# A change to a kernel

A Trainium2 kernel in raw Bass. Each change is traced through the code before it is run; then its result is given, and at the end why.

## The inputs

From the reference program:

~~~python
kernel_name = 'mk_decoder_postln_d1_seqx_r4_c12c78'
~~~

The reference program's inputs, by name, type and shape:

~~~text
x: float32 [16, 112, 256]
ctx_768: float32 [16, 375, 192]
L0_attn_Wq: float32 [256, 256]
L0_attn_Wk: float32 [256, 256]
L0_attn_Wv: float32 [256, 256]
L0_attn_Wfc: float32 [256, 256]
L0_attn_bfc: float32 [256]
L0_attn_gamma: float32 [256]
L0_attn_beta: float32 [256]
L0_xattn_Wq: float32 [256, 256]
L0_xattn_bq: float32 [256]
L0_xattn_Wk: float32 [192, 256]
L0_xattn_bk: float32 [256]
L0_xattn_Wv: float32 [192, 256]
L0_xattn_bv: float32 [256]
L0_xattn_Wo: float32 [256, 256]
L0_xattn_bo: float32 [256]
L0_ffn_w_gate: float32 [704, 256]
L0_ffn_w_up: float32 [704, 256]
L0_ffn_w_down: float32 [256, 704]
~~~

## The kernel

This version passes the check below. Parts that the changes do not touch are left out, as marked.

~~~python
from contextlib import ExitStack
import concourse.bass as bass
from concourse import mybir
F32 = mybir.dt.float32
BF16 = mybir.dt.bfloat16
U32 = mybir.dt.uint32
I32 = mybir.dt.int32
ALU = mybir.AluOpType
ACT = mybir.ActivationFunctionType
X = mybir.AxisListType.X
B, N, D = 16, 112, 256
NK, DC = 375, 192
H, HD = 16, 16
FF, BLK = 704, 16
KC, KP = 3, 125
DK = D // 128
CK = DC // 2
WP, WJ = 88, 8
FT = [(c * 128, min(128, FF - c * 128)) for c in range((FF + 127) // 128)]
TERMS = [(0, 3), (1, 2), (2, 1)]
ROWS = 16 * sum(n for _, n in TERMS)
SHIFT = 3
CLAMP = 10000.0
# ... lines 24 to 29 stand in the diff
FFN_LOOPED = B - 6
def exists(it, s):
    return not isinstance(it, int) or 0 <= s < B
def seq(it, s):
# ... lines 34 to 36 left out
class Steps:
    def __init__(self, base=0):
        self.base, self.n = base, 0
    def next(self):
        self.n += 1
        return self.base + self.n
def decoder_layer(nc, x, ctx_in, Wq, Wk, Wv, Wfc, bfc, gamma, beta, xWq, xbq, xWk, xbk, xWv, xbv, xWo, xbo,
                  w_gate, w_up, w_down, out):
    ctx = ExitStack()
    with ctx:
# ... lines 47 to 49 left out
        def sem(name, credit=0):
            made = ctx.enter_context(nc.semaphore(name))
            if credit:
                credited.append((made, credit))
            return made
        def two(name, credit=0):
            return [sem(f"{name}{p}", credit) for p in range(2)]
        ident = sb("ident", [128, 128])
# ... lines 58 to 60 left out
        heads = sb("heads", [N, B, D])
# ... lines 62 to 64 left out
        xwq, xwo = (sb(n, [128, DK, D]) for n in ("xwq", "xwo"))
        xwk, xwv = (sb(n, [CK, 2, D]) for n in ("xwk", "xwv"))
        bfc_b, gamma_b, beta_b, bo_b = (sb(n, [N, D]) for n in ("bfc_b", "gamma_b", "beta_b", "bo_b"))
        bv_b = sb("bv_b", [KP, D])
        bqT, bkT, bvT = (sb(n, [128, DK]) for n in ("bqT", "bkT", "bvT"))
        wgT, wuT = sb("wgT", [128, DK, FF]), sb("wuT", [128, DK, FF])
        wdT = sb("wdT", [128, len(FT), D])
        causal = sb("causal", [N, N])
        mhalf = sb("mhalf", [128, 1])
        clampc = sb("clampc", [N, 1])
        arena = sb("arena", [128, 12288])
        place = [0]
        def carve(words):
# ... lines 78 to 87 stand in the diff
        prob = [carve(KC * 4 * N).rearrange("p (c n) -> p c n", c=KC) for _ in range(4)]
        place[0] = 0
        hat = [carve(FF) for _ in range(2)]
        hq = [carve(FF) for _ in range(2)]
        fh = [[carve(FF) for _ in range(2)] for _ in range(2)]
        fx = [[carve(D) for _ in range(2)] for _ in range(2)]
        hqT = [carve(len(FT) * N).rearrange("p (c n) -> p c n", n=N) for _ in range(2)]
        att = [carve(D) for _ in range(2)]
        attT = [carve(DK * N).rearrange("p (k n) -> p k n", n=N) for _ in range(2)]
        xq = [carve(D) for _ in range(2)]
        xqT = [carve(DK * N).rearrange("p (k n) -> p k n", n=N) for _ in range(2)]
        yo = [carve(D) for _ in range(2)]
        place[0] = 0
        xs, hs, vs, x1s = ([carve(D)[0:N] for _ in range(4)] for _ in range(4))
        xsT, hT = ([carve(DK * N).rearrange("p (k n) -> p k n", n=N) for _ in range(4)] for _ in range(2))
        qkT = [carve(2 * DK * N).rearrange("p (k n) -> p k n", n=N) for _ in range(4)]
# ... lines 104 to 109 stand in the diff
        rstd = [sb(f"rstd{p}", [N, 2]) for p in range(2)]
        mvy, rstdy = ([sb(f"{n}{p}", [N, 2]) for p in range(2)] for n in ("mvy", "rstdy"))
        cx = [sb(f"cx{p}", [KP, KC, DC]) for p in range(2)]
        cxsum = [sb(f"cxsum{p}", [CK, 2]) for p in range(2)]
        cxT = [sb(f"cxT{p}", [CK, 2, NK]) for p in range(2)]
        parts_flat = [sb(f"parts{p}", [128, 3 * DK * (NK + N)], BF16) for p in range(2)]
        parts = [t[:].rearrange("p (t m k) -> p t m k", t=3, m=DK) for t in parts_flat]
        by_head = [t[:, 0:2 * DK * D].bitcast(F32) for t in parts_flat]
# ... lines 118 to 127 left out
        scale = [sb(f"scale{p}", [128, 2 * 128]) for p in range(2)]
# ... lines 129 to 132 left out
        k_dram = nc.dram_tensor("k_parts", [2, 3, 2, HD, H // 2, NK], BF16).ap()
        q_dram = nc.dram_tensor("q_parts", [2, 3, 2, HD, H // 2, N], BF16).ap()
        floor_dram = nc.dram_tensor("floor_rows", [2, H * N], F32).ap()
        ps = ctx.enter_context(nc.psum_tensor("ps", [128, 8 * 512], F32))
        bank = [ps[:, i * 512:(i + 1) * 512] for i in range(8)]
        self_w, cross_w, ffn_w = sem("self_w"), sem("cross_w"), sem("ffn_w")
        consts = sem("consts")
# ... lines 140 to 146 stand in the diff
        qk_ps, qk_ok, v_ps, v_ok, bfc_ok = sem("qk_ps"), sem("qk_ok"), sem("v_ps"), sem("v_ok"), sem("bfc_ok")
        s_ps, s_masked, s_max, p_ok, pT_ps, pT_ok = (sem(n) for n in ("s_ps", "s_masked", "s_max", "p_ok", "pT_ps", "pT_ok"))
        pv_ps, h_sum, hvar_ok, hroot_ok = (sem(n) for n in ("pv_ps", "h_sum", "hvar_ok", "hroot_ok"))
        h_ok, hT_ps, hT_ok, fc_ps = sem("h_ok"), sem("hT_ps"), sem("hT_ok"), sem("fc_ps")
        x1_sum, x1var_ok, x1root_ok = (sem(n) for n in ("x1_sum", "x1var_ok", "x1root_ok"))
        x1_ok, x1T_ps, x1T_ok = sem("x1_ok"), sem("x1T_ps"), sem("x1T_ok")
        c_in, cT_ps, cT_ok = two("c_in"), sem("cT_ps"), sem("cT_ok")
        k_ps, k_hi, k_rest = sem("k_ps"), sem("k_hi"), sem("k_rest")
        vx_ps, vx_ok, q_ps, q_hi, q_rest = sem("vx_ps"), sem("vx_ok"), sem("q_ps"), sem("q_hi"), sem("q_rest")
        vm_ps, vm_ok = sem("vm_ps"), sem("vm_ok")
        split_ok = sem("split_ok")
        to_dram = [two("to_dram_low"), two("to_dram_high")]
        stacked = [two("stacked_low"), two("stacked_high")]
        sx_ps, sx_max = sem("sx_ps"), sem("sx_max", 3)
        neg_ok, mparts_ok, floor_ok = sem("neg_ok"), sem("mparts_ok"), sem("floor_ok")
        mT_ps, mT_ok = sem("mT_ps"), sem("mT_ok")
        mrow_in, floor_out, floor_in = two("mrow_in", 16), two("floor_out", 16), two("floor_in")
        st_ps, exp_ok, clip_ok = sem("st_ps"), sem("exp_ok", 2), sem("clip_ok")
        prob_free = sem("prob_free", 4)
        oT_ok, o_ps, heads_ok = sem("oT_ok", 1), sem("o_ps"), sem("heads_ok")
        nan_cnt, nan_ps, nan_ok = sem("nan_cnt"), sem("nan_ps"), sem("nan_ok")
        bo_ok = sem("bo_ok")
        att_ok, aT_ps, aT_cp, aT_ok = sem("att_ok"), sem("aT_ps"), sem("aT_cp"), sem("aT_ok")
        wo_ps, x2_sum, x2_ok = sem("wo_ps"), sem("x2_sum"), sem("x2_ok")
        xgrid_ok, xq_ok, xqT_ps, xqT_ok = sem("xgrid_ok"), sem("xq_ok"), sem("xqT_ps"), sem("xqT_ok")
        gate_ps, up_ps, silu_ok, hidden_ok = sem("gate_ps"), sem("up_ps"), sem("silu_ok"), sem("hidden_ok")
        hgrid_ok, hq_ok, hqT_ps, hqT_ok = sem("hgrid_ok"), sem("hq_ok"), sem("hqT_ps"), sem("hqT_ok")
        dn_ps, y_sum, y_ok = sem("dn_ps"), sem("y_sum"), sem("y_ok")
        y_out = two("y_out", 16)
        xvar_ok, xroot_ok, yvar_ok, yroot_ok = sem("xvar_ok"), sem("xroot_ok"), sem("yvar_ok"), sem("yroot_ok")
        block = ctx.enter_context(nc.Block())
        @block.sync
        def _(sp):
            def rows_of(w):
                return w.rearrange("(k p) n -> p k n", p=128)
            sp.dma_start(wq[:], rows_of(Wq)).then_inc(self_w, 16)
            sp.dma_start(wk[:], rows_of(Wk)).then_inc(self_w, 16)
            sp.dma_start(wv[:], rows_of(Wv)).then_inc(self_w, 16)
            sp.dma_start(wfc[:], rows_of(Wfc)).then_inc(self_w, 16)
# ... lines 186 to 194 stand in the diff
            sp.dma_start(xwv[:], xWv.rearrange("(k p) n -> p k n", p=CK)).then_inc(cross_w, 16)
            sp.dma_start(bo_b[:], xbo.partition_broadcast(N)).then_inc(cross_w, 16)
            sp.dma_start(bv_b[:], xbv.partition_broadcast(KP)).then_inc(cross_w, 16)
            for k in range(DK):
                sp.dma_start(bqT[:, k:k + 1], xbq[k * 128:(k + 1) * 128].rearrange("(h d) -> d h", d=HD), allow_slow_non_contiguous=True).then_inc(cross_w, 16)
# ... lines 200 to 208 stand in the diff
                    sp.wait_ge(x1_sum, b - 3)
                    sp.sem_inc(waits_met, 1)
                    sp.dma_start(xs[q], x[b]).then_inc(x_in[q], 16)
            def context(b, u, p):
                sp.dma_start(cx[p][:], ctx_in[b].rearrange("(p c) d -> p c d", c=KC)).then_inc(c_in[p], 16)
            def parts_out(b, u, p, half, first=False):
                sp.wait_ge(split_ok, 4 * b + 3 + half)
                sp.sem_inc(waits_met, 1)
                if not first:
                    sp.wait_ge(stacked[half][p], 16 * 6 * u)
                    sp.sem_inc(waits_met, 1)
                for to, of in ((k_dram, parts[p][:, :, half, 0:NK]), (q_dram, parts[p][:, :, half, NK:NK + N])):
                    sp.dma_start(to[p, :, half].rearrange("t d h k -> (d h) t k"), of).then_inc(to_dram[half][p], 16)
            def stacks_in(b, u, p, half, first=False):
                sp.wait_ge(to_dram[half][p], 32 * (u + 1))
                sp.sem_inc(waits_met, 1)
                if not first:
                    sp.wait_ge(exp_ok, GROUPS * (b - 2) + GROUPS // 2 * (half + 1) + 2)
                    sp.sem_inc(waits_met, 1)
                lo, hi, row = half * H // 2, (half + 1) * H // 2, 0
                for part, times in TERMS:
                    keys_of = k_dram[p, part, half].rearrange("d h k -> d (h k)").unsqueeze(0).broadcast_to([times, HD, H // 2 * NK])
# ... lines 231 to 234 left out
            def rows_in(b, u, p):
                sp.wait_ge(mT_ok, b + 1)
                sp.sem_inc(waits_met, 1)
# ... lines 238 to 240 left out
            def floor_rows(b, u, p, first=False):
                sp.wait_ge(floor_out[p], 16 * (u + 1) + 16)
                sp.sem_inc(waits_met, 1)
                if not first:
                    sp.wait_ge(clip_ok, 4 * b)
                    sp.sem_inc(waits_met, 1)
                sp.dma_start(floor_b[:], floor_dram[p].partition_broadcast(KP)).then_inc(floor_in[p], 16)
            def cross_step(it, s):
# ... lines 249 to 253 left out
                if not static or s + 4 < B:
                    sp.wait_ge(cT_ps, 2 * (it * 2 + s + 3))
                    sp.sem_inc(waits_met, 1)
# ... lines 257 to 285 left out
            with sp.Fori(0, B // 2) as it:
                for p in range(2):
                    b = it * 2 + p
                    sp.wait_ge(y_ok, b + 1)
                    sp.sem_inc(waits_met, 1)
# ... lines 291 to 293 left out
            sp.sem_inc(waits_met, 1)
        @block.tensor
        def _(pe):
            def mm(o, l, r, start=True, stop=True):
                return nc.tensor.matmul(o, l, r, start=start, stop=stop)
# ... lines 299 to 324 stand in the diff
                if exists(it, s + 3):
                    b, u, q = a
                    pe.wait_ge(x_in[q], 16 * (u + 1))
                    if not isinstance(it, int) or s > 0:
                        pe.wait_ge(x1T_ok, b - 3)
                    for k in range(DK):
                        last = turn(bank[0][:, k * N:(k + 1) * N], xs[q][:, k * 128:(k + 1) * 128], ident[0:N, 0:N])
                    last.then_inc(xT_ps, 1)
                if exists(it, s + 2):
                    b, u, q = c
                    pe.wait_ge(qk_ok, b + 1)
                    if not isinstance(it, int) or b > 0:
# ... lines 337 to 340 left out
                if exists(it, s + 1):
# ... lines 342 to 344 left out
                    if not isinstance(it, int) or b > 0:
                        pe.wait_ge(h_sum, b)
                    mm(bank[5][0:N, 0:D], prT[q], vs[q]).then_inc(pv_ps, 1)
                if exists(it, s):
                    b, u, q = e
                    pe.wait_ge(hT_ok, b + 1)
                    if not isinstance(it, int) or b > 0:
# ... lines 352 to 366 left out
                if exists(it, s + 2):
                    b, u, q = c
                    pe.wait_ge(p_ok, b + 1)
                    turn(bank[4][0:N, 0:N], pr[q], ident[0:N, 0:N]).then_inc(pT_ps, 1)
# ... lines 371 to 399 left out
            pe.wait_ge(cross_w, 16 * 11)
            pe.wait_ge(scaled, 9)
# ... lines 402 to 450 left out
            def turn_maxima(b, u, p, first=False):
# ... lines 452 to 455 left out
                pe.sem_inc(waits_met, 1)
                turn(bank[7][0:3 * H, 0:N // 2].bitcast(BF16), mparts[p][:].rearrange("q t h -> q (t h)"), identb[0:N, 0:N])
                turn(bank[7][0:H, 256:256 + N], floor[p][:], ident[0:N, 0:N]).then_inc(mT_ps, 1)
            def heads_of(b, u, p, i):
                pe.wait_ge(clip_ok, 4 * b + i + 1)
                if i == 0:
                    pe.wait_ge(oT_ok, b + 1)
                    pe.wait_ge(vm_ok, min(b + 3, B) if isinstance(b, int) else b + 3)
# ... lines 464 to 553 left out
            for s in range(3):
# ... lines 555 to 570 left out
                if s:
                    pe.wait_ge(vm_ok, s)
                mean_value(1, None, s)
                if s == 0:
# ... lines 575 to 580 stand in the diff
            for h in range(3):
                scores(*seq(0, 1), h)
            cross_step(0, 0)
            with pe.Fori(0, LOOPED // 2) as it:
# ... lines 585 to 594 left out
            def turn_att(b, u, p, first=False):
# ... lines 596 to 598 left out
                for k in range(DK):
                    last = turn(bank[0][:, k * N:(k + 1) * N], att[p][0:N, k * 128:(k + 1) * 128], ident[0:N, 0:N])
# ... lines 601 to 626 left out
            def down(b, u, p, first=False):
# ... lines 628 to 630 left out
                for c, (o, m) in enumerate(FT):
                    last = mm(bank[1][0:N, D:2 * D], hqT[p][0:m, c, :], wdT[0:m, c, :], start=(c == 0), stop=(c == len(FT) - 1))
                last.then_inc(dn_ps, 1)
            def ffn_step(it, s):
# ... lines 635 to 638 left out
                if exists(it, s - 1):
                    down(*seq(it, s - 1), first=isinstance(it, int) and s == 1)
# ... lines 641 to 649 left out
                    ffn_step(it, s)
            for s in range(FFN_LOOPED + 2, B + 1):
                ffn_step(0, s)
        @block.scalar
# ... lines 654 to 670 stand in the diff
                    act.wait_ge(xT_ps, b + 1)
                    copy(xsT[q], bank[0][:, 0:DK * N].rearrange("p (k n) -> p k n", n=N)).then_inc(xT_ok, 1)
                if exists(it, s + 2):
                    b, u, q = seq4(it, s + 2)
# ... lines 675 to 677 left out
                    copy(prT[q], bank[4][0:N, 0:N]).then_inc(pT_ok, 1)
                if exists(it, s + 3):
                    b, u, q = seq4(it, s + 3)
                    act.wait_ge(v_ps, b + 1)
                    copy(vs[q], bank[2][0:N, 0:D]).then_inc(v_ok, 1)
                if exists(it, s + 1):
                    b, u, q = seq4(it, s + 1)
                    act.wait_ge(hT_ps, b + 1)
                    copy(hT[q], bank[6][:, 0:DK * N].rearrange("p (k n) -> p k n", n=N)).then_inc(hT_ok, 1)
                if exists(it, s):
                    b, u, q = seq4(it, s)
                    act.wait_ge(x1T_ps, b + 1)
                    copy(x1T[:, :, bass.ds(b * N, N)], bank[0][:, DK * N:2 * DK * N].rearrange("p (k n) -> p k n", n=N)).then_inc(x1T_ok, 1)
# ... lines 691 to 697 left out
            act.wait_ge(cross_w, 16 * 11)
            act.wait_ge(scaled, 9)
            def context_turned(b, u, p, k):
                act.wait_ge(cT_ps, 2 * b + k + 1)
                nc.scalar.activation(cxT[p][:, k, :], bank[3][0:CK, 0:NK], ACT.Identity, accum_out=cxsum[p][:, k:k + 1]).then_inc(cT_ok, 1)
            def queries_high(b, u, p, first=False):
                act.wait_ge(q_ps, b + 1)
                act.wait_ge(vx_ok, 1 if first else 2 * b - 1)
                for m in range(DK):
                    nc.scalar.activation(parts[p][:, 0, m, NK:NK + N], bank[3][:, D + m * N:D + (m + 1) * N], ACT.Identity,
                                         bias=bqT[:, m:m + 1]).then_inc(q_hi, 1)
# ... lines 709 to 722 left out
            def rows_of_maxima(b, u, p):
# ... lines 724 to 727 left out
                copy(floorT[p][:], bank[7][0:H, 256:256 + N]).then_inc(mT_ok, 1)
            def weights(b, u, p, g):
# ... lines 730 to 733 left out
                nc.scalar.activation(prob[i][0:KP, c, :], bank[4 + g % 2][0:KP, 0:4 * N], ACT.Exp,
                                     accum_out=wsum[:, bass.ds(b * GROUPS + g, 1)]).then_inc(exp_ok, 1)
            def heads_sum(b, u, p):
                act.wait_ge(prob_free, 4 * (b + 1) + 4)
                copy(oT[p][:], bank[6][:, 0:4 * N].rearrange("p (i n) -> p i n", n=N)).then_inc(oT_ok, 1)
# ... lines 739 to 771 left out
            for s in range(3):
                context_turned(*seq(0, s), 0)
                context_turned(*seq(0, s), 1)
                if s < 2:
                    keys_high(*seq(0, s), 0, first=True)
# ... lines 777 to 782 stand in the diff
            with act.Fori(0, LOOPED // 2) as it:
                for s in range(1, 3):
                    cross_step(it, s)
            for s in range(LOOPED + 1, B):
# ... lines 787 to 790 left out
            def ffn_step(it, s):
                if exists(it, s - 1):
                    b, u, p = seq(it, s - 1)
                    act.wait_ge(hqT_ps, b + 1)
                    copy(hqT[p][:, 0:4, :], bank[6][:, 0:4 * N].rearrange("p (c n) -> p c n", n=N))
                    copy(hqT[p][:, 4, :], bank[7][:, 0:N])
                    copy(hqT[p][0:64, 5, :], bank[7][0:64, N:2 * N]).then_inc(hqT_ok, 1)
                if exists(it, s + 2):
                    b, u, p = seq(it, s + 2)
                    act.wait_ge(aT_ps, b + 1)
                    copy(attT[p], bank[0][:, 0:DK * N].rearrange("p (k n) -> p k n", n=N)).then_inc(aT_cp, 1)
                if exists(it, s + 3):
                    b, u, p = seq(it, s + 3)
                    copy(att[p][0:N], heads[:, bass.ds(b, 1), :].rearrange("q b d -> q (b d)")).then_inc(att_ok, 1)
                if exists(it, s + 1):
                    b, u, p = seq(it, s + 1)
                    act.wait_ge(xqT_ps, b + 1)
                    copy(xqT[p], bank[1][:, 0:DK * N].rearrange("p (k n) -> p k n", n=N)).then_inc(xqT_ok, 1)
                    act.wait_ge(gate_ps, b + 1)
                    for u in range(2):
                        last = nc.scalar.activation(hat[p][0:N, u * FF // 2:(u + 1) * FF // 2], bank[2 + u][0:N, 0:FF // 2], ACT.Silu)
# ... lines 812 to 815 left out
                for s in range(2, 4):
                    ffn_step(it, s)
            for s in range(FFN_LOOPED + 2, B + 1):
                ffn_step(0, s)
# ... lines 820 to 887 stand in the diff
                    b, u, q = seq4(it, s)
# ... lines 889 to 908 stand in the diff
                    nc.vector.tensor_scalar(x1[:, b, :], x1s[q], mv_x[q][:, 0:1], rstd_x[q][:, 1:2], ALU.subtract, ALU.mult).then_inc(dve_step, 1)
                    dve.wait_ge(dve_step, steps.next())
# ... lines 911 to 916 stand in the diff
                steps = Steps(it * SS + base)
                for s in range(1, 5):
                    self_step(it, s)
            assert steps.n == SS, steps.n
# ... lines 921 to 928 left out
            def values(b, u, p, chunks, first=False, queries_of=None):
# ... lines 930 to 935 left out
                for n, c in enumerate(chunks):
                    last = nc.vector.tensor_tensor(vx[p][:, c, :, 0:HD], bank[3][0:KP, n * D:(n + 1) * D].rearrange("p (h d) -> p h d", d=HD),
                                                   bv_b[:].rearrange("p (h d) -> p h d", d=HD), ALU.add)
                last.then_inc(vx_ok, 1)
            def queries_rest(b, u, p):
                dve.wait_ge(q_hi, DK * (b + 1))
                for m in range(DK):
                    last = nc.vector.scalar_tensor_tensor(out=rest[p][:, m, NK:NK + N], in0=bank[3][:, D + m * N:D + (m + 1) * N], scalar=bqT[:, m:m + 1],
                                                          in1=parts[p][:, 0, m, NK:NK + N], op0=ALU.add, op1=ALU.subtract)
                last.then_inc(q_rest, 1)
            def keys_rest(b, u, p, m, first=False):
# ... lines 947 to 949 left out
                nc.vector.scalar_tensor_tensor(out=rest[p][:, m, 0:NK], in0=bank[3][:, 0:NK], scalar=bkT[:, m:m + 1],
                                               in1=parts[p][:, 0, m, 0:NK], op0=ALU.add, op1=ALU.subtract).then_inc(k_rest, 1)
            def maxima(b, u, p, *hs):
                for h in hs:
                    dve.wait_ge(sx_ps, H * b + h + 1)
                    nc.vector.tensor_reduce(nmx[p][:, H + h:H + h + 1], bank[h % 3][0:N, 0:NK], X, ALU.max, negate=True).then_inc(sx_max, 1)
            def shifts(b, u, p):
# ... lines 957 to 960 left out
                dve.wait_ge(dve_step, steps.next())
                nc.vector.tensor_tensor(nmx[p][:, H:2 * H], nmx[p][:, 0:H], mparts[p][:, 0, :], ALU.subtract).then_inc(dve_step, 1)
                dve.wait_ge(dve_step, steps.next())
                nc.vector.tensor_copy(mparts[p][:, 1, :], nmx[p][:, H:2 * H]).then_inc(dve_step, 1)
                dve.wait_ge(dve_step, steps.next())
                nc.vector.tensor_tensor(mparts[p][:, 2, :], nmx[p][:, H:2 * H], mparts[p][:, 1, :], ALU.subtract).then_inc(mparts_ok, 1)
# ... lines 967 to 972 left out
            def heads_out(b, u, p):
                dve.wait_ge(o_ps, b + 1)
                o4 = bank[7][0:N, :].rearrange("q (h e) -> q h e", e=32)
                nc.vector.reciprocal(rden[p][:], o4[:, :, HD]).then_inc(dve_step, 1)
                dve.wait_ge(dve_step, steps.next())
                nc.vector.tensor_tensor(heads[:, bass.ds(b, 1), :].rearrange("q b (h d) -> q (b h) d", d=HD), o4[:, :, 0:HD],
                                        rden[p][:].unsqueeze(2).broadcast_to([N, H, HD]), ALU.mult).then_inc(heads_ok, 1)
# ... lines 980 to 1044 left out
            nc.vector.tensor_reduce(flag[:, B * GROUPS:B * GROUPS + 1], bank[0][:, 0:B * GROUPS], X, ALU.max).then_inc(dve_step, 1)
            dve.wait_ge(dve_step, steps.next())
# ... lines 1047 to 1052 left out
            def ffn_step(it, s):
                if exists(it, s + 1):
                    b, u, p = seq(it, s + 1)
                    nb = D // BLK
                    grid(steps, N, of_row(b), scale[p][0:N, 0:nb], scale[p][0:N, nb:2 * nb], fx[p][0][0:N], fx[p][1][0:N]).then_inc(xgrid_ok, 1)
                if exists(it, s + 2):
                    b, u, p = seq(it, s + 2)
                    nc.vector.tensor_copy(vmean[p][:, :, :], vmeanT[:, :, bass.ds(b, 1)]).then_inc(dve_step, 1)
                    dve.wait_ge(dve_step, steps.next())
                    dve.wait_ge(aT_cp, b + 1)
                    dve.sem_inc(waits_met, 1)
# ... lines 1064 to 1067 left out
                if exists(it, s):
                    b, u, p = seq(it, s)
                    nb = FF // BLK
                    lo = 2 * D // BLK
                    grid(steps, N, hat[p][0:N], scale[p][0:N, lo:lo + nb], scale[p][0:N, lo + nb:lo + 2 * nb], fh[p][0][0:N], fh[p][1][0:N]).then_inc(hgrid_ok, 1)
                if exists(it, s + 2):
                    b, u, p = seq(it, s + 2)
                    dve.wait_ge(wo_ps, b + 1)
                    nc.vector.tensor_tensor(of_row(b), bank[0][0:N, DK * N:DK * N + D], of_row(b), ALU.add).then_inc(x2_sum, 1)
                    dve.wait_ge(x2_sum, b + 1)
                    dve.sem_inc(waits_met, 1)
                    centre(steps, st6[p], mv[p], of_row(b)).then_inc(xvar_ok, 1)
                if exists(it, s - 1):
# ... lines 1081 to 1085 left out
                    nc.vector.tensor_tensor(yo[p][0:N], bank[1][0:N, D:2 * D], of_row(b), ALU.add).then_inc(y_sum, 1)
                    dve.wait_ge(y_sum, b + 1)
                    centre(steps, st6[p], mvy[p], yo[p][0:N]).then_inc(yvar_ok, 1)
                if exists(it, s + 2):
                    b, u, p = seq(it, s + 2)
                    dve.wait_ge(xroot_ok, b + 1)
                    nc.vector.tensor_scalar(of_row(b), of_row(b), mv[p][:, 0:1], rstd[p][:, 1:2], ALU.subtract, ALU.mult).then_inc(x2_ok, 1)
# ... lines 1093 to 1100 left out
                if exists(it, s - 1):
                    b, u, p = seq(it, s - 1)
                    dve.wait_ge(yroot_ok, b + 1)
                    nc.vector.tensor_scalar(yo[p][0:N], yo[p][0:N], mvy[p][:, 0:1], rstdy[p][:, 1:2], ALU.subtract, ALU.mult).then_inc(y_ok, 1)
                if exists(it, s + 2):
                    dve.wait_ge(x2_ok, it * 2 + s + 3)
                if exists(it, s + 1):
                    dve.wait_ge(hidden_ok, it * 2 + s + 2)
                    dve.sem_inc(waits_met, 1)
# ... lines 1110 to 1122 left out
        def _(pool):
            for free, credit in credited:
                pool.sem_inc(free, credit)
            steps = Steps()
            for t in (ident, identb, causal):
                nc.gpsimd.memset(t[:], 0.0).then_inc(pool_step, 1)
                pool.wait_ge(pool_step, steps.next())
            for t in (ident, identb):
                nc.gpsimd.affine_select(out=t[:], in_=t[:], compare_op=ALU.not_equal, fill=1.0, base=0, pattern=[[-1, 128]], channel_multiplier=1).then_inc(pool_step, 1)
                pool.wait_ge(pool_step, steps.next())
            nc.gpsimd.affine_select(out=causal[:], in_=causal[:], compare_op=ALU.is_ge, fill=-3e38, base=0, pattern=[[-1, N]], channel_multiplier=1).then_inc(pool_step, 1)
            pool.wait_ge(pool_step, steps.next())
            nc.gpsimd.memset(mhalf[:], -0.5).then_inc(pool_step, 1)
            pool.wait_ge(pool_step, steps.next())
            nc.gpsimd.memset(clampc[:], -CLAMP).then_inc(pool_step, 1)
            pool.wait_ge(pool_step, steps.next())
            nc.gpsimd.memset(ones[:], 1.0).then_inc(pool_step, 1)
            pool.wait_ge(pool_step, steps.next())
            for p in range(2):
                nc.gpsimd.memset(vx[p][:], 0.0).then_inc(pool_step, 1)
                pool.wait_ge(pool_step, steps.next())
                nc.gpsimd.memset(vx[p][:, :, :, HD:HD + 1], 1.0).then_inc(pool_step, 1)
                pool.wait_ge(pool_step, steps.next())
            nc.gpsimd.memset(flag[:, B * GROUPS:], 0.0).then_inc(consts, 1)
            base = steps.n
            def root(steps, mean_var, to):
                pool.sem_inc(waits_met, 1)
                nc.gpsimd.tensor_scalar(to[:, 0:1], mean_var[:, 1:2], EPS, None, ALU.add).then_inc(pool_step, 1)
                pool.wait_ge(pool_step, steps.next())
                return nc.gpsimd.tensor_tensor(to[:, 1:2], to[:, 0:1], mhalf[0:N, :], ALU.pow)
            pool.wait_ge(self_w, 16 * 7)
            def self_step(it, s):
# ... lines 1155 to 1162 left out
                if exists(it, s + 3):
                    b, u, q = seq4(it, s + 3)
                    pool.wait_ge(xT_ps, b + 1)
                    pool.sem_inc(waits_met, 1)
                    nc.gpsimd.tensor_tensor(xs[q], xs[q], bfc_b[:], ALU.add).then_inc(bfc_ok, 1)
# ... lines 1168 to 1179 left out
            def split(b, u, p, first=False):
                if not first:
                    for half in range(2):
                        pool.wait_ge(to_dram[half][p], 32 * u)
                        pool.sem_inc(waits_met, 1)
                for lo, hi, m in ((0, NK, 0), (NK, NK + N, 0), (NK, NK + N, 1), (0, NK, 1)):
# ... lines 1186 to 1189 left out
                    pool.sem_inc(waits_met, 1)
                    nc.gpsimd.tensor_copy(parts[p][:, 1, m, lo:hi], rest[p][:, m, lo:hi]).then_inc(pool_step, 1)
                    pool.wait_ge(pool_step, steps.next())
                    nc.gpsimd.tensor_tensor(parts[p][:, 2, m, lo:hi], rest[p][:, m, lo:hi], parts[p][:, 1, m, lo:hi], ALU.subtract).then_inc(split_ok, 1)
# ... lines 1194 to 1196 left out
            pool.wait_ge(cross_w, 16 * 11)
            nc.gpsimd.tensor_tensor(x1[:], x1[:], bo_b[:].unsqueeze(1).broadcast_to([N, B, D]), ALU.add).then_inc(bo_ok, 1)
# ... lines 1199 to 1205 left out
            def rescale(grid_ok, b, values, scales, to):
                pool.wait_ge(grid_ok, b + 1)
                pool.sem_inc(waits_met, 1)
                blocks = lambda a: a.rearrange("p (b e) -> p b e", e=BLK)
                nb = values.free_size() // BLK
# ... lines 1211 to 1261 left out
~~~

## The check

Each version is built for the chip and then run in the instruction-level simulator with its race detector on. The run must end, and the outputs must be finite and agree with the reference within bounds. A version can fail by a data race, a semaphore race, a deadlock, NaN or inf, wrong values, a read of memory that it has not written, or a refusal by the build. The simulator fills memory that was never written with NaN and refuses most reads of bytes that still belong to an earlier tile.

## Change 1, to the kernel above

~~~diff
--- before.py
+++ after.py
@@ -24,6 +24,8 @@
 EPS = 1e-5
 GROUPS = 4 * KC
 ROUNDER = 1.5 * 2.0 ** 22
+W_STEPS, W_CHUNKS = 10, B
+FREE = (0, 1, 2, 4, 5, 7)
 TWO_ONES = 1.0 + 0x3F80 * 2.0 ** -23
 LOOPED = B - 6
 SELF_LOOPED = B - 4
@@ -78,10 +80,6 @@
             place[0] += words
             assert place[0] <= 12288
             return arena[:, place[0] - words:place[0]]
-        raw_g = carve(WJ * D).rearrange("p (j k) -> p j k", k=D)
-        raw_u = carve(WJ * D).rearrange("p (j k) -> p j k", k=D)
-        raw_d = carve(2 * FF).rearrange("p (j k) -> p j k", k=FF)
-        tmp = [carve(WJ * D) for _ in range(3)]
         place[0] = 0
         kst_words = [carve(H * NK // 2) for _ in range(2)]
         kst = [w.bitcast(BF16).rearrange("p (h k) -> p h k", k=NK) for w in kst_words]
@@ -104,6 +102,10 @@
         sc, pr, prT = ([carve(N)[0:N] for _ in range(4)] for _ in range(3))
         row, st_h, st_x = ([carve(6)[0:N] for _ in range(4)] for _ in range(3))
         mv_h, rstd_h, mv_x, rstd_x = ([carve(2)[0:N] for _ in range(4)] for _ in range(4))
+        raw_gu = heads[0:WP].rearrange("p b d -> p (b d)")
+        raw_d_words = carve(2 * FF)
+        raw_d = raw_d_words.rearrange("p (j k) -> p j k", k=FF)
+        tmp = [carve(FF) for _ in range(2)]
         rest = [sb(f"rest{p}", [128, DK, NK + N]) for p in range(2)]
         st6 = [sb(f"st6{p}", [N, 6]) for p in range(2)]
         mv = [sb(f"mv{p}", [N, 2]) for p in range(2)]
@@ -140,7 +142,7 @@
         waits_met = sem("waits_met")
         dve_step = sem("dve_step")
         pool_step = sem("pool_step")
-        w_quant, w_turned, w_kept = sem("w_quant"), sem("w_turned"), sem("w_kept")
+        w_step, w_turned, w_kept = sem("w_step"), sem("w_turned"), sem("w_kept")
         scaled = sem("scaled")
         stacks_one = sem("stacks_one")
         x_in, xT_ps, xT_ok = [sem(f"x_in{i}") for i in range(4)], sem("xT_ps"), sem("xT_ok")
@@ -186,9 +188,8 @@
             sp.dma_start(bfc_b[:], bfc.partition_broadcast(N)).then_inc(self_w, 16)
             sp.dma_start(gamma_b[:], gamma.partition_broadcast(N)).then_inc(self_w, 16)
             sp.dma_start(beta_b[:], beta.partition_broadcast(N)).then_inc(self_w, 16)
-            sp.dma_start(raw_g[0:WP], w_gate.rearrange("(j p) k -> p j k", p=WP)).then_inc(ffn_w, 16)
-            sp.dma_start(raw_u[0:WP], w_up.rearrange("(j p) k -> p j k", p=WP)).then_inc(ffn_w, 16)
-            sp.dma_start(raw_d, w_down.rearrange("(j p) k -> p j k", p=128)).then_inc(ffn_w, 16)
+            for b in range(4):
+                sp.dma_start(xs[b], x[b]).then_inc(x_in[b], 16)
             sp.dma_start(by_head[0].rearrange("p (k n) -> p k n", k=DK), rows_of(xWq)).then_inc(cross_w, 16)
             sp.dma_start(xwo[:], rows_of(xWo)).then_inc(cross_w, 16)
             sp.dma_start(by_head[1][0:CK].rearrange("p (k n) -> p k n", k=2), xWk.rearrange("(k p) n -> p k n", p=CK)).then_inc(cross_w, 16)
@@ -200,9 +201,9 @@
             sp.dma_start(bvT[:], xbv.rearrange("(k p) -> p k", p=128), allow_slow_non_contiguous=True).then_inc(cross_w, 16)
             for k in range(DK):
                 sp.dma_start(bkT[:, k:k + 1], xbk[k * 128:(k + 1) * 128].rearrange("(h d) -> d h", d=HD), allow_slow_non_contiguous=True).then_inc(cross_w, 16)
-            sp.wait_ge(w_kept, 14)
-            for b in range(4):
-                sp.dma_start(xs[b], x[b]).then_inc(x_in[b], 16)
+            for w, of in enumerate((w_gate, w_up)):
+                sp.dma_start(raw_gu[:, w * WJ * D:(w + 1) * WJ * D].rearrange("p (j k) -> p j k", k=D), of.rearrange("(j p) k -> p j k", p=WP)).then_inc(ffn_w, 16)
+            sp.dma_start(raw_d, w_down.rearrange("(j p) k -> p j k", p=128)).then_inc(ffn_w, 16)
             with sp.Fori(0, B // 4 - 1) as it:
                 for s in range(4, 8):
                     b, u, q = seq4(it, s)
@@ -299,26 +300,6 @@
             def turn(o, i, idt):
                 return nc.tensor.transpose(o, i, idt)
             pe.wait_ge(consts, 1)
-            n = 0
-            for w, raw in enumerate((raw_g, raw_u)):
-                pe.wait_ge(w_quant, w + 1)
-                for k in range(DK):
-                    for jh in range(2):
-                        if n >= 8:
-                            pe.wait_ge(w_kept, n - 7)
-                        for j in range(4):
-                            last = turn(bank[n % 8][:, j * WP:(j + 1) * WP], raw[0:WP, jh * 4 + j, k * 128:(k + 1) * 128], ident[0:WP, 0:WP])
-                        last.then_inc(w_turned, 1)
-                        n += 1
-            pe.wait_ge(w_quant, 3)
-            for c, (o, m) in enumerate(FT):
-                if n >= 8:
-                    pe.wait_ge(w_kept, n - 7)
-                for j in range(2):
-                    last = turn(bank[n % 8][0:m, j * 128:(j + 1) * 128], raw_d[:, j, o:o + m], ident[:, :])
-                last.then_inc(w_turned, 1)
-                n += 1
-            pe.wait_ge(w_kept, 14)
             pe.wait_ge(self_w, 16 * 7)
             def self_step(it, s):
                 a, c, d, e = (seq4(it, s + n) for n in (3, 2, 1, 0))
@@ -575,6 +556,25 @@
                     keys_gone(s, 1)
                     values(*seq(0, 0), (0, 1))
                     pe.wait_ge(vx_ok, 2)
+            pe.wait_ge(w_step, W_STEPS * W_CHUNKS)
+            n = 0
+            for w in range(2):
+                raw = raw_gu[:, w * WJ * D:(w + 1) * WJ * D].rearrange("p (j k) -> p j k", k=D)
+                for k in range(DK):
+                    for jh in range(2):
+                        if n >= 6:
+                            pe.wait_ge(w_kept, n - 5)
+                        for j in range(4):
+                            last = turn(bank[FREE[n % 6]][:, j * WP:(j + 1) * WP], raw[:, jh * 4 + j, k * 128:(k + 1) * 128], ident[0:WP, 0:WP])
+                        last.then_inc(w_turned, 1)
+                        n += 1
+            for c, (o, m) in enumerate(FT):
+                pe.wait_ge(w_kept, n - 5)
+                for j in range(2):
+                    last = turn(bank[FREE[n % 6]][0:m, j * 128:(j + 1) * 128], raw_d[:, j, o:o + m], ident[:, :])
+                last.then_inc(w_turned, 1)
+                n += 1
+            pe.wait_ge(w_kept, 14)
             for h in range(H):
                 scores(*seq(0, 0), h)
             turn_maxima(*seq(0, 0), first=True)
@@ -654,17 +654,6 @@
         def _(act):
             def copy(o, i):
                 return nc.scalar.copy(o, i)
-            n = 0
-            for w, WT in enumerate((wgT, wuT)):
-                for k in range(DK):
-                    for jh in range(2):
-                        act.wait_ge(w_turned, n + 1)
-                        copy(WT[:, k, jh * 352:(jh + 1) * 352], bank[n % 8][:, 0:352]).then_inc(w_kept, 1)
-                        n += 1
-            for c, (o, m) in enumerate(FT):
-                act.wait_ge(w_turned, n + 1)
-                copy(wdT[0:m, c, :], bank[n % 8][0:m, 0:D]).then_inc(w_kept, 1)
-                n += 1
             def self_step(it, s):
                 if exists(it, s + 3):
                     b, u, q = seq4(it, s + 3)
@@ -777,6 +766,17 @@
                     queries_high(*seq(0, s), first=True)
                     keys_high(*seq(0, s), 1, first=True)
                     mean_value(*seq(0, s))
+            n = 0
+            for w, WT in enumerate((wgT, wuT)):
+                for k in range(DK):
+                    for jh in range(2):
+                        act.wait_ge(w_turned, n + 1)
+                        copy(WT[:, k, jh * 352:(jh + 1) * 352], bank[FREE[n % 6]][:, 0:352]).then_inc(w_kept, 1)
+                        n += 1
+            for c, (o, m) in enumerate(FT):
+                act.wait_ge(w_turned, n + 1)
+                copy(wdT[0:m, c, :], bank[FREE[n % 6]][0:m, 0:D]).then_inc(w_kept, 1)
+                n += 1
             floor_of(*seq(0, 0))
             rows_of_maxima(*seq(0, 0))
             cross_step(0, 0)
@@ -820,68 +820,96 @@
         @block.vector
         def _(dve):
             def grid(steps, P, src, sc_, rs, t0, t1):
-                nb = src.free_size() // BLK
-                blocks = lambda a: a.rearrange("p (b e) -> p b e", e=BLK)
-                v = nc.vector
-                v.tensor_reduce(sc_, blocks(src), X, ALU.max, apply_absolute_value=True).then_inc(dve_step, 1)
+                scale_of(P, src, sc_).then_inc(dve_step, 1)
                 dve.wait_ge(dve_step, steps.next())
-                v.tensor_scalar(sc_, sc_, 1.0 / 6.0, 1e-12, ALU.mult, ALU.max).then_inc(dve_step, 1)
+                guard(sc_).then_inc(dve_step, 1)
                 dve.wait_ge(dve_step, steps.next())
-                v.reciprocal(rs, sc_).then_inc(dve_step, 1)
+                nc.vector.reciprocal(rs, sc_).then_inc(dve_step, 1)
                 dve.wait_ge(dve_step, steps.next())
-                v.tensor_scalar(rs, rs, 1.0 - 2.0 ** -22, None, ALU.mult).then_inc(dve_step, 1)
+                nudge(rs).then_inc(dve_step, 1)
                 dve.wait_ge(dve_step, steps.next())
-                v.tensor_tensor(blocks(t0), blocks(src), rs.unsqueeze(2).broadcast_to([P, nb, BLK]), ALU.mult).then_inc(dve_step, 1)
+                by_block(P, t0, src, rs).then_inc(dve_step, 1)
                 dve.wait_ge(dve_step, steps.next())
-                v.tensor_scalar(t1.bitcast(U32), t0.bitcast(U32), 0x7F800000, None, ALU.bitwise_and).then_inc(dve_step, 1)
+                power(t1, t0).then_inc(dve_step, 1)
                 dve.wait_ge(dve_step, steps.next())
-                v.tensor_scalar(t1, t1, 1.0, ROUNDER, ALU.max, ALU.mult).then_inc(dve_step, 1)
+                rounder(t1).then_inc(dve_step, 1)
                 dve.wait_ge(dve_step, steps.next())
-                v.tensor_tensor(t0, t0, t1, ALU.add).then_inc(dve_step, 1)
+                nc.vector.tensor_tensor(t0, t0, t1, ALU.add).then_inc(dve_step, 1)
                 dve.wait_ge(dve_step, steps.next())
-                return v.tensor_tensor(t0, t0, t1, ALU.subtract)
+                return nc.vector.tensor_tensor(t0, t0, t1, ALU.subtract)
+            def scale_of(P, src, sc_):
+                return nc.vector.tensor_reduce(sc_, src.rearrange("p (b e) -> p b e", e=BLK), X, ALU.max, apply_absolute_value=True)
+            def guard(sc_):
+                return nc.vector.tensor_scalar(sc_, sc_, 1.0 / 6.0, 1e-12, ALU.mult, ALU.max)
+            def nudge(rs):
+                return nc.vector.tensor_scalar(rs, rs, 1.0 - 2.0 ** -22, None, ALU.mult)
+            def by_block(P, to, src, factors):
+                return nc.vector.tensor_tensor(to.rearrange("p (b e) -> p b e", e=BLK), src.rearrange("p (b e) -> p b e", e=BLK),
+                                               factors.unsqueeze(2).broadcast_to([P, factors.free_size(), BLK]), ALU.mult)
+            def power(to, a):
+                return nc.vector.tensor_scalar(to.bitcast(U32), a.bitcast(U32), 0x7F800000, None, ALU.bitwise_and)
+            def rounder(e):
+                return nc.vector.tensor_scalar(e, e, 1.0, ROUNDER, ALU.max, ALU.mult)
             steps = Steps()
-            dve.wait_ge(ffn_w, 48)
-            for n, (raw, P, L) in enumerate(((raw_g, WP, WJ * D), (raw_u, WP, WJ * D), (raw_d, 128, 2 * FF))):
-                flat = raw[0:P].rearrange("p j k -> p (j k)")
-                s = scale[0][0:P, 0:L // BLK]
-                r = scale[1][0:P, 0:L // BLK]
-                grid(steps, P, flat, s, r, tmp[0][0:P, 0:L], tmp[1][0:P, 0:L]).then_inc(dve_step, 1)
-                dve.wait_ge(dve_step, steps.next())
-                nc.vector.tensor_tensor(flat.rearrange("p (b e) -> p b e", e=BLK), tmp[0][0:P, 0:L].rearrange("p (b e) -> p b e", e=BLK),
-                                        s.unsqueeze(2).broadcast_to([P, L // BLK, BLK]), ALU.mult).then_inc(w_quant, 1)
-                dve.wait_ge(w_quant, n + 1)
-            dve.wait_ge(cross_w, 16 * 11)
             dve.wait_ge(consts, 1)
-            for w, P, factor, raw in ((xwq, 128, HD ** -0.5, by_head[0]), (xwk, CK, 1.0, by_head[1])):
-                for km in range(2 * DK):
-                    columns = slice(km * 128, (km + 1) * 128)
-                    nc.vector.tensor_scalar(w[:].rearrange("p k n -> p (k n)")[:, columns].rearrange("p (d h) -> p h d", d=HD),
-                                            raw[0:P, columns].rearrange("p (h d) -> p h d", d=HD), factor, None, ALU.mult).then_inc(scaled, 1)
-            nc.vector.tensor_scalar(bqT[:], bqT[:], HD ** -0.5, None, ALU.mult).then_inc(scaled, 1)
             def centre(steps, stats, mean_var, y):
                 nc.vector.bn_stats(stats[:], y).then_inc(dve_step, 1)
                 dve.wait_ge(dve_step, steps.next())
                 dve.sem_inc(waits_met, 1)
                 return nc.vector.bn_aggr(mean_var[:], stats[:])
             dve.wait_ge(self_w, 16 * 7)
+            def chunk(it, s):
+                if not isinstance(it, int):
+                    return raw_gu[:, bass.ds((it * 4 + s + 3) * D, D)], WP, it * 4 + s + 1
+                if s in (-1, 0):
+                    return raw_gu[:, (s + 1) * 2 * D:(s + 2) * 2 * D], WP, s + 1
+                if s in (B - 3, B - 2):
+                    return raw_d_words[:, (s - B + 3) * FF:(s - B + 4) * FF], 128, s + 1
+                return None
             def self_step(it, s):
+                part = chunk(it, s)
+                if part:
+                    w, P, c = part
+                    done = c * W_STEPS
+                    words = w.free_size()
+                    nb = words // BLK
+                    sc_, rs, t0, t1 = scale[0][0:P, 0:nb], scale[0][0:P, nb:2 * nb], tmp[0][0:P, 0:words], tmp[1][0:P, 0:words]
+                    if s == -1:
+                        dve.wait_ge(ffn_w, 48)
+                    else:
+                        dve.wait_ge(w_step, done)
+                    dve.sem_inc(waits_met, 1)
+                    scale_of(P, w, sc_).then_inc(w_step, 1)
                 if exists(it, s + 2):
                     b, u, q = seq4(it, s + 2)
                     dve.wait_ge(s_ps, b + 1)
                     nc.vector.scalar_tensor_tensor(out=sc[q], in0=bank[3][0:N, 0:N], scalar=D ** -0.5, in1=causal[:],
                                                    op0=ALU.mult, op1=ALU.add).then_inc(s_masked, 1)
+                    if part:
+                        dve.wait_ge(w_step, done + 1)
+                        guard(sc_).then_inc(w_step, 1)
                     dve.wait_ge(s_masked, b + 1)
                     nc.vector.tensor_reduce(row[q][:, 0:1], sc[q], X, ALU.max, negate=True).then_inc(s_max, 1)
+                if part:
+                    dve.wait_ge(w_step, done + 2)
+                    nc.vector.reciprocal(rs, sc_).then_inc(w_step, 1)
                 if exists(it, s + 1):
                     b, u, q = seq4(it, s + 1)
                     dve.wait_ge(p_ok, b + 1)
                     nc.vector.reciprocal(row[q][:, 2:3], row[q][:, 1:2]).then_inc(dve_step, 1)
+                if part:
+                    dve.wait_ge(w_step, done + 3)
+                    nudge(rs).then_inc(w_step, 1)
+                if exists(it, s + 1):
                     dve.wait_ge(dve_step, steps.next())
                     dve.wait_ge(pv_ps, b + 1)
                     dve.wait_ge(v_ok, b + 1)
                     nc.vector.scalar_tensor_tensor(out=hs[q], in0=bank[5][0:N, 0:D], scalar=row[q][:, 2:3], in1=vs[q],
                                                    op0=ALU.mult, op1=ALU.add).then_inc(h_sum, 1)
+                if part:
+                    dve.wait_ge(w_step, done + 4)
+                    by_block(P, t0, w, rs).then_inc(w_step, 1)
+                if exists(it, s + 1):
                     dve.wait_ge(h_sum, b + 1)
                     centre(steps, st_h[q], mv_h[q], hs[q]).then_inc(hvar_ok, 1)
                 if exists(it, s):
@@ -889,20 +917,38 @@
                     dve.wait_ge(fc_ps, b + 1)
                     dve.wait_ge(bfc_ok, b + 1)
                     nc.vector.tensor_tensor(x1s[q], bank[7][0:N, 0:D], xs[q], ALU.add).then_inc(x1_sum, 1)
+                if part:
+                    dve.wait_ge(w_step, done + 5)
+                    power(t1, t0).then_inc(w_step, 1)
+                if exists(it, s):
                     dve.wait_ge(x1_sum, b + 1)
                     centre(steps, st_x[q], mv_x[q], x1s[q]).then_inc(x1var_ok, 1)
+                if part:
+                    dve.wait_ge(w_step, done + 6)
+                    rounder(t1).then_inc(w_step, 1)
                 if exists(it, s + 1):
                     b, u, q = seq4(it, s + 1)
                     dve.wait_ge(hroot_ok, b + 1)
                     nc.vector.tensor_scalar(hs[q], hs[q], mv_h[q][:, 0:1], rstd_h[q][:, 1:2], ALU.subtract, ALU.mult).then_inc(dve_step, 1)
+                if part:
+                    dve.wait_ge(w_step, done + 7)
+                    nc.vector.tensor_tensor(t0, t0, t1, ALU.add).then_inc(w_step, 1)
+                if exists(it, s + 1):
                     dve.wait_ge(dve_step, steps.next())
                     nc.vector.tensor_tensor(hs[q], hs[q], gamma_b[:], ALU.mult).then_inc(dve_step, 1)
+                if part:
+                    dve.wait_ge(w_step, done + 8)
+                    nc.vector.tensor_tensor(t0, t0, t1, ALU.subtract).then_inc(w_step, 1)
+                if exists(it, s + 1):
                     dve.wait_ge(dve_step, steps.next())
                     nc.vector.tensor_tensor(hs[q], hs[q], beta_b[:], ALU.add).then_inc(h_ok, 1)
                 if exists(it, s + 3):
                     b, u, q = seq4(it, s + 3)
                     dve.wait_ge(qk_ps, b + 1)
                     nc.vector.tensor_copy(qkT[q], bank[1][:, 0:4 * N].rearrange("p (k n) -> p k n", n=N)).then_inc(qk_ok, 1)
+                if part:
+                    dve.wait_ge(w_step, done + 9)
+                    by_block(P, w, t0, sc_).then_inc(w_step, 1)
                 if exists(it, s):
                     b, u, q = seq4(it, s)
                     dve.wait_ge(x1root_ok, b + 1)
@@ -911,6 +957,13 @@
                     nc.vector.tensor_scalar(x1s[q], x1s[q], mv_x[q][:, 0:1], rstd_x[q][:, 1:2], ALU.subtract, ALU.mult).then_inc(x1_ok, 1)
             for s in range(-3, 1):
                 self_step(0, s)
+            dve.wait_ge(cross_w, 16 * 11)
+            for w, P, factor, raw in ((xwq, 128, HD ** -0.5, by_head[0]), (xwk, CK, 1.0, by_head[1])):
+                for km in range(2 * DK):
+                    columns = slice(km * 128, (km + 1) * 128)
+                    nc.vector.tensor_scalar(w[:].rearrange("p k n -> p (k n)")[:, columns].rearrange("p (d h) -> p h d", d=HD),
+                                            raw[0:P, columns].rearrange("p (h d) -> p h d", d=HD), factor, None, ALU.mult).then_inc(scaled, 1)
+            nc.vector.tensor_scalar(bqT[:], bqT[:], HD ** -0.5, None, ALU.mult).then_inc(scaled, 1)
             base = steps.base + steps.n
             SS = 24
             with dve.Fori(0, SELF_LOOPED // 4) as it:
~~~

### Trace

1. Inventory, in diff order.
 - Constants `W_STEPS, W_CHUNKS = 10, B` and `FREE = (0, 1, 2, 4, 5, 7)` are added.
 - The carves `raw_g`, `raw_u`, `raw_d` and three `tmp` leave the first arena layout.
 - `raw_gu` becomes a view of `heads[0:WP]`. `raw_d_words` and two `tmp` of FF words are carved after the self-attention buffers.
 - Semaphore `w_quant` becomes `w_step`.
 - SP: the first four `x` loads move early and lose their wait on `w_kept`; the three FFN loads move after the cross loads.
 - PE: the weight transposes move behind the cross prologue and use banks 0, 1, 2, 4, 5, 7 after `wait_ge(w_step, 160)`.
 - ACT: the copies into `wgT`, `wuT`, `wdT` move likewise.
 - DVE: `grid` is split into helpers. The weight grid becomes 10 steps per chunk, interleaved with `self_step`. The scaling of `xwq`, `xwk`, `bqT` moves after the prologue steps.

2. Arena space. xs, hs, vs, x1s take 16 * 256 = 4096 words. xsT and hT take 8 * 224 = 1792, giving 5888. qkT takes 4 * 448, giving 7680. sc, pr, prT take 12 * 112, giving 9024. row, st_h, st_x take 72, giving 9096. The four mv/rstd groups take 32, giving 9128. raw_d_words takes 1408, giving 10536, and tmp takes 1408, giving 11944. The assert allows 12288, so the carve fits. The self-attention buffers do not overlap `raw_d` or `tmp`.

3. `raw_gu` shape. `heads` is [112, 16, 256]; the first 88 partitions flatten to 4096 words. Two weights of WJ * D = 2048 words fill it exactly. The loads write 0:2048 and 2048:4096 under the same name. The first printed DVE writer of `heads` after the weight steps is `heads_out`, which needs `o_ps` and so comes after the PE has passed `w_kept >= 14`. That overlap is ordered.

4. Early `x` loads. Can they hit bytes somebody else is using? The old sharer raw_g no longer sits at the start of the arena, and these are the first writes of `xs[0..3]`. Each `x_in[b]` gets 16, and PE waits 16 * (u + 1) with u = 0 for the first round. Closed.

5. Which chunks exist?
 - s = -1: columns 0:512, c = 0. s = 0: columns 512:1024, c = 1.
 - Loop it = 0, s = 1: start (0 + 1 + 3) * 256 = 1024, c = 2. Middle trip it = 1, s = 2: start 9 * 256 = 2304, c = 7. Last it = 2, s = 4: start 15 * 256 = 3840, end 4096, c = 13.
 - s = 13: raw_d words 0:704, c = 14. s = 14: words 704:1408, c = 15.
 Coverage is complete, with 16 chunks and an intended total of 160. Chunk widths 512, 256 and 704 fit `tmp` of 704; scale needs at most 2 * 44 = 88 of its 256 columns.

6. The chain inside one chunk, with done = 10c. The increments are scale_of (+1), guard (+2), reciprocal (+3), nudge (+4), by_block (+5), power (+6), rounder (+7), add (+8), subtract (+9), by_block (+10). The waits are done, done+1, and so on up to done+9, each before its reader. The Trainium skill's VectorE page states that the pipeline drain does not make a same-engine read after write safe; here each dependent read has a semaphore wait, so a chunk that runs every step is ordered. At s = -1 the first wait is `ffn_w >= 48`, three loads of 16, which SP issues without any wait on DVE.

7. Do all ten steps run for each chunk? Most of them stand under a bare `if part:`. The second does not. It stands inside:
 `if exists(it, s + 2):` ... `if part:` `dve.wait_ge(w_step, done + 1)` `guard(sc_).then_inc(w_step, 1)`.
 `exists` returns `not isinstance(it, int) or 0 <= s < B`.
 - s = -1: exists(0, 1) is true. s = 0: exists(0, 2) is true.
 - Loop trips: `it` is not an int, so it is true.
 - s = 13: exists(0, 15) is true.
 - s = 14: exists(0, 16) asks 0 <= 16 < 16, which is false. The guard is not emitted.

8. Follow c = 15, done = 150. Chunk 14 ends with w_step = 150, so the wait for 150 passes and scale_of brings it to 151. The next weight instruction is under a bare `if part:`: `dve.wait_ge(w_step, done + 2)`, that is 152. Could another increment supply the missing one? Every printed increment of `w_step` is a step of this chain on the same DVE queue, and all the remaining ones are behind this wait. The value stays at 151 and DVE stops.

9. The tail call that gives s = 14 lies in left-out lines (921 to 928). Can it avoid this? The prologue covers s = -3..0 and the loop up to sequence position 12, so the later positions need the tail. If the tail calls `self_step(0, 14)`, step 8 holds. If it never reaches chunk 15, the total is at most 150, and PE still waits at `pe.wait_ge(w_step, W_STEPS * W_CHUNKS)` for 160. Either reading ends in a wait that nothing can meet.

10. Bystanders. PE, blocked at 160, never issues the weight transposes, so ACT stays at `w_turned >= 1` in its moved block. Nothing outside DVE feeds `w_step`.

11. Remaining places, briefly. `SS = 24`: the weight steps use `w_step`, and the number of `steps.next()` calls per self step is unchanged, so the assert stands. The moved scaling needs `cross_w >= 176`, which SP issues independently; it gives 4 + 4 + 1 = 9 increments of `scaled`, matching PE's and ACT's waits. `grid` keeps its eight `steps.next()` calls.

12. PE and ACT bank rotation: n = 0..7 for gate and up plus 6 for down is 14. At n = 6 the wait is `w_kept >= 1`, so bank 0 has been copied before reuse; at n = 13 it is `>= 8`, covering n = 7 in the same bank. ACT indexes the same `FREE[n % 6]`. The left-out prologue lines decide whether banks 0, 1, 2, 4, 5, 7 are idle at that point, but execution does not get there.

13. Operand legality. The new views are SBUF fp32 on DVE, with outputs in SBUF; the bitwise AND uses U32 views of both sides as `grid` did. Nothing printed suggests a refusal.

14. Weighing. The one fault found is certain on every schedule: the guard of the last chunk is tied to `exists(it, s + 2)`, so `w_step` stops at 151 against a wait for 152. It comes before the PE reads the quantised weights, so wrong values cannot appear first. No printed race precedes it. The forecast is a hang of the vector queue in the tail of the self-attention phase.

Verdict before the run: it deadlocks (chance of passing: 3 in 100).

### Result

The version deadlocked.

~~~text
DeadlockException: Deadlock detected!
simulate(): machine quiescent with 15 timeline(s) still parked — deadlock:
  Core 0: DVE waits for an instruction of its own.
  The program has branches, so an instruction said to be still to come may never run.
  Core 0: DVE is stuck at I-4624 (Reciprocal, kernel.py:895): w_step (Sem107) is 151 and must be >= 152. DVE I-4624 (Reciprocal, kernel.py:895) would add 1, but DVE is stuck at it; 7 more instructions would add to it.
  Core 0: PL is stuck at I-6278 (EventSemaphore, just before kernel.py:1203): hvar_ok (Sem131) is 15 and must be 
~~~

## Trying a fix

Steps 7 and 8 found this: the stuck `Reciprocal` is that of chunk 15 at s = 14, where `exists(0, 16)` is false and drops the guard, so `w_step` is 151 against 152. The Pool line (`hvar_ok` is 15) is cut. The guard has to run under `part` alone.

~~~diff
--- before.py
+++ after.py
@@ -886,7 +886,8 @@
                     nc.vector.scalar_tensor_tensor(out=sc[q], in0=bank[3][0:N, 0:N], scalar=D ** -0.5, in1=causal[:],
                                                    op0=ALU.mult, op1=ALU.add).then_inc(s_masked, 1)
-                    if part:
-                        dve.wait_ge(w_step, done + 1)
-                        guard(sc_).then_inc(w_step, 1)
+                if part:
+                    dve.wait_ge(w_step, done + 1)
+                    guard(sc_).then_inc(w_step, 1)
+                if exists(it, s + 2):
                     dve.wait_ge(s_masked, b + 1)
                     nc.vector.tensor_reduce(row[q][:, 0:1], sc[q], X, ALU.max, negate=True).then_inc(s_max, 1)
~~~

Every chunk now emits ten increments, so chunk 15 ends at 160 and the wait of PE is met. Instruction order is unchanged wherever `s + 2` exists, `b` and `q` keep their values into the second block, and `steps.n` stays 24 in the loop. The other nine steps already stand under a bare `part`. The risk left is a fault that the hang hid, in the moved transposes over banks 0, 1, 2, 4, 5, 7 or in left-out arena users; the printed waits appear to order them. Chance of passing: 88 in 100.

The patched version passed the check.

The run confirms that all sixteen chunks complete and that PE's wait for 160 is met in the simulator; the patched version was not run on a chip. The patch cures the fault. It adds only the guard of chunk 15 with that guard's own wait, gives up none of the interleaving, and keeps the old order wherever `exists(it, s + 2)` holds. No other weight step stands under a stage's condition. The bank order that the forecast left partly to unprinted users raised no race.

## Why change 1 failed

The deciding rule comes from the code: a wait on a semaphore needs increments that add up to the value it names, so a link of the chain must be emitted whenever the links behind it are. Before the change the weight grid ran straight through under no `exists` test, so no pipeline position could drop a link. A chip would hang too (not run): the Trainium skill's page on debugging hangs lists unsatisfiable semaphore waits as a cause.

The trace in hindsight. The verdict was right, and steps 7 and 8 decided it. Step 9 rested on left-out tail lines; the result settles that the tail reaches chunk 15.

Step 10 is false in "PE, blocked at 160". The self-attention steps precede that wait on PE, and `pe.wait_ge(hT_ok, b + 1)` needs 16 for b = 15. The `hs` for b = 15 is finished on DVE behind the stuck reciprocal, so PE stops there at the latest, and likely sooner, since it must turn that `hs` itself before ACT can raise `hT_ok`. For the same reason "ACT stays at `w_turned >= 1`" is wrong: `hT_ok` for b = 15 is an ACT copy in its own self-attention steps, and ACT stops there or earlier.

The bank doubt of step 12 is settled only by the patched version, in the simulator.

To carry over. When a semaphore-counted chain is interleaved into a software-pipelined step, check at the first and last positions that each link is emitted wherever the links that wait for it are; the condition of a neighbouring stage may fail there.
